# A change to a kernel

A Trainium2 kernel in raw Bass for eight cores. Each change is traced through the code before it is run; then its result is given, and at the end why.

## The inputs

From the reference program:

~~~python
kernel_name = 'mk_recurrent_d1_jaxref_1024_19e06c'
def setup_inputs(seed: int = 0):
    np.random.seed(seed)
    _w = jnp.asarray
    def _L0_attn_setup():
        import jax, jax.numpy as jnp
        import numpy as np
        EMBED_DIM = 1024
        NUM_HEADS = 16
        CONTEXT = 250
        MAX_PERIOD = 10000.0
        HEAD_DIM = EMBED_DIM // NUM_HEADS
        def _apply_rope(q, k):
            B, H, T, D = q.shape
            ds = jnp.arange(D // 2, dtype=jnp.float32)
            freqs = jnp.exp(ds * (-np.log(MAX_PERIOD) * 2.0 / D))
            ts = jnp.arange(T, dtype=jnp.float32)
            ang = ts[:, None] * freqs[None, :]
            cos = jnp.cos(ang)
            sin = jnp.sin(ang)
            def rot(x):
                xr = x.reshape(B, H, T, D // 2, 2)
                xa, xb = (xr[..., 0], xr[..., 1])
                ya = xa * cos - xb * sin
                yb = xa * sin + xb * cos
                return jnp.stack([ya, yb], axis=-1).reshape(B, H, T, D)
            return (rot(q), rot(k))
        key = jax.random.key(seed)
        k1, k2, k3 = jax.random.split(key, 3)
        B, T = (2, 2048)
        query = jax.random.normal(k1, (B, T, EMBED_DIM), jnp.float32)
        in_proj_w = jax.random.normal(k2, (3 * EMBED_DIM, EMBED_DIM), jnp.float32) * EMBED_DIM ** (-0.5)
        out_proj_w = jax.random.normal(k3, (EMBED_DIM, EMBED_DIM), jnp.float32) * EMBED_DIM ** (-0.5)
        return {'query': query, 'in_proj_w': in_proj_w, 'out_proj_w': out_proj_w}
    _L0_attn_in = _L0_attn_setup()
    def _L0_ffn_setup():
        import jax, jax.numpy as jnp
        import numpy as np
        import math
        D_IN = 1024
        FEATURES = (4096, 4096, 1024)
        BATCH, SEQ = (8, 2048)
        def _conn_dense(kernel_bool, x):
            w = jnp.where(kernel_bool, jnp.float32(1.0), jnp.float32(-1.0))
            return x @ w
        key = jax.random.key(seed)
        kx, kk0, kk1, kk2 = jax.random.split(key, 4)
        x = jax.random.normal(kx, (BATCH, SEQ, D_IN), dtype=jnp.float32)
        k0 = jax.random.randint(kk0, (2 * D_IN, FEATURES[0]), 0, 2).astype(jnp.bool_)
        k1 = jax.random.randint(kk1, (FEATURES[0], FEATURES[1]), 0, 2).astype(jnp.bool_)
        k2 = jax.random.randint(kk2, (FEATURES[1], FEATURES[2]), 0, 2).astype(jnp.bool_)
        s0 = jnp.asarray(1.0 / math.sqrt(2 * D_IN), dtype=jnp.float32)
        s1 = jnp.asarray(1.0 / math.sqrt(FEATURES[0]), dtype=jnp.float32)
        s2 = jnp.asarray(1.0 / math.sqrt(FEATURES[1]), dtype=jnp.float32)
        return {'x': x, 'k0': k0, 'k1': k1, 'k2': k2, 's0': s0, 's1': s1, 's2': s2}
    _L0_ffn_in = _L0_ffn_setup()
    _d = {
        "L0_attn_query": _L0_attn_in["query"],
        "L0_attn_in_proj_w": _L0_attn_in["in_proj_w"],
        "L0_attn_out_proj_w": _L0_attn_in["out_proj_w"],
        "L0_ffn_k0": _L0_ffn_in["k0"],
        "L0_ffn_k1": _L0_ffn_in["k1"],
        "L0_ffn_k2": _L0_ffn_in["k2"],
        "L0_ffn_s0": _L0_ffn_in["s0"],
        "L0_ffn_s1": _L0_ffn_in["s1"],
        "L0_ffn_s2": _L0_ffn_in["s2"],
    }
    _x0 = _d["L0_attn_query"]
    _d["L0_attn_query"] = jax.random.normal(jax.random.fold_in(jax.random.key(seed), 1), (8, 2048, 1024), dtype=_x0.dtype)
    del _x0
    return _d
~~~

## The kernel

This version passes the check below. Parts that the changes do not touch are left out, as marked.

~~~python
import numpy as np
import ml_dtypes
import concourse.bass as bass
import concourse.mybir as mybir
from concourse.bass_utils import run_bass_kernel_spmd
F32 = mybir.dt.float32
F16 = mybir.dt.float16
BF16 = mybir.dt.bfloat16
F8 = mybir.dt.float8e4
U8 = mybir.dt.uint8
U16 = mybir.dt.uint16
U32 = mybir.dt.uint32
AF = mybir.ActivationFunctionType
ALU = mybir.AluOpType
T_SEQ = 2048
DM = 1024
NB = 4
NEG_BIG = -1.0e30
H2_SCALE = 2.0 ** -10
F1_ORDER = [1, 6, 2, 7, 5, 4, 3]
FT_ORDER = [1, 2, 6, 7, 4, 5, 3]
FT_OUT = {2: "c11", 4: "c21", 5: "c22", 3: "c12"}
QUAD_OF = {"c11": "a11", "c21": "a21", "c22": "a22", "c12": "a12"}
F2_ORDERS = [[1, 2, 5, 6, 7, 4, 3]] + [[1, 5, 2, 6, 7, 4, 3]] * (NB - 2) + [[1, 5, 6, 7, 4, 3, 2]]
OUTPUTS = [["c11", "c22", "c21", "c12"]] * (NB - 1) + [["c22", "c21", "c12", "c11"]]
OUTPUT_OF = {2: "c11", 7: "c22", 4: "c21", 3: "c12"}
QUAD = dict(a11=0, a21=1, a12=2, a22=3, s2=4, s3=5, s4=6)
LEFT = {1: "a11", 2: "a12", 3: "s4", 4: "a22", 5: "a21", 6: "s2", 7: "s3"}
BANK = {1: 0, 2: 0, 6: 1, 7: 1, 4: 1, 5: 2, 3: 2}
RAW = {1: 0, 2: 2, 3: 3}
TSUM = {5: 0, 6: 1, 7: 2, 4: 3}
FIRST_F = 8
ROUNDS = ["f q f k f".split()] * 2 + ["f q f k f v".split()] * 4 + ["f q f v k f v".split(), "f q v f k f v".split()]
LN_SLOT = [4, 17, 30, 43]
WP_ORDER = [("qk", 0), ("qk", 1), ("v", 0), ("v", 1), ("qk", 2), ("qk", 3), ("qk", 4), ("qk", 5), ("qk", 6),
            ("v", 2), ("v", 3), ("qk", 7)]
WP_CASTS = {-1: 2, 0: 3, 1: 5, 2: 6, 3: 7, 4: 8, 5: 9, 6: 12, 7: 12}
KEPT0 = 8
WO_TILE = [0, 2, 3, 1]
OP_BEFORE = [{2: [0], 3: [1], 7: [2], 8: [3], 10: [4], 11: [5], 12: [6], 13: [7]}] * (NB - 1)
OP_BEFORE += [{2: [0], 3: [1], 8: [2], 9: [3], 10: [4], 11: [5], 12: [6], 13: [7]}]
def out_tile(b, n):
    th, fh = {"c11": (0, 0), "c22": (1, 1), "c21": (1, 0), "c12": (0, 1)}[OUTPUTS[b][n // 2]]
    return 2 * th + n % 2, fh
def build_nc():
    nc = bass.Bass("TRN2", target_bir_lowering=False, dynamic_dma_scratch_size=4096)
    dx = nc.dram_tensor("x", [T_SEQ, DM], F32, kind="ExternalInput")
    dwp = nc.dram_tensor("wp", [16, 128, 2048], F32, kind="ExternalInput")
    dk0a = nc.dram_tensor("k0a", [8, 128, 4096], U8, kind="ExternalInput")
    dk0b = nc.dram_tensor("k0b", [8, 128, 4096], U8, kind="ExternalInput")
    dk1 = nc.dram_tensor("k1", [8, 4, 128, 4096], U8, kind="ExternalInput")
    dk2 = nc.dram_tensor("k2", [4, 2, 128, 4096], U8, kind="ExternalInput")
    dmask = nc.dram_tensor("c_mask", [128, 384], F32, kind="ExternalInput")
    dsc = nc.dram_tensor("sc", [128, 3], F32, kind="ExternalInput")
    dident = nc.dram_tensor("c_ident", [128, 128], F16, kind="ExternalInput")
    dcos = nc.dram_tensor("c_cos", [128, T_SEQ], F32, kind="ExternalInput")
    dsin = nc.dram_tensor("c_sin", [128, T_SEQ], F32, kind="ExternalInput")
    dout = nc.dram_tensor("out", [T_SEQ, DM], F32, kind="ExternalOutput")
    dw0 = nc.dram_tensor("w0s", [8, 128, 4096], U8, kind="Internal")
    dw1 = nc.dram_tensor("w1s", [8, 4, 128, 4096], U8, kind="Internal")
    dw2 = nc.dram_tensor("w2s", [4, 2, 128, 4096], U8, kind="Internal")
    dwb = nc.dram_tensor("wps", [16, 128, 2048], BF16, kind="Internal")
    def sbuf(name, shape, dtype):
        return nc.alloc_sbuf_tensor(name, shape, dtype)
    def at(name, shape, dtype, base, off):
        return nc.alloc_sbuf_tensor_at(name, shape, dtype, offset=nc.lookup_mloc(base).addr + off)
    xn = sbuf("xn", [128, 8 * 512], F16)
    h1 = sbuf("h1", [128, 7 * 4096], F16)
    h2 = sbuf("h2", [128, 4 * 4096], F16)
# ... lines 70 to 77 left out
    xr = sbuf("xr", [128, 1024], F16)
# ... lines 79 to 81 left out
    s1h = [at(f"s1h_{i}", [128, 512], F16, s1[i], 0) for i in range(2)]
    s2h = [at(f"s2h_{i}", [128, 512], F16, s2[i], 0) for i in range(2)]
    s3h = [at(f"s3h_{i}", [128, 512], F16, s3[i], 0) for i in range(2)]
# ... lines 85 to 98 left out
    Pb = [at(f"P{i}", [128, 1536], F16, att, 6144 + i * 3072) for i in range(2)]
    PT = [at(f"PT{i}", [128, 3072], F16, att, 12288 + i * 6144) for i in range(2)]
# ... lines 101 to 106 left out
    ps = [nc.alloc_psum_tensor(f"ps{i}", [128, 512], F32) for i in range(8)]
    def sem(name):
        return nc.alloc_semaphore(name)
# ... lines 110 to 131 left out
    s_pt = [[sem(f"dma_probT{i}_{h}") for h in range(2)] for i in range(2)]
    s_xT = sem("dma_xT")
    s_hT = {q: [sem(f"dma_h2T_{q}_{c}") for c in range(2)] for q in ("c11", "c21", "c22", "c12")}
# ... lines 135 to 139 left out
    p_av = sem("pe_av")
# ... lines 141 to 144 left out
    a_c11 = sem("act_c11")
    a_r22 = sem("act_c22")
    a_r21 = sem("act_c21")
    a_r12 = sem("act_c12")
# ... lines 149 to 169 left out
    v_xn = sem("dve_ln_norm")
# ... lines 171 to 188 left out
    v_p = sem("dve_prob")
# ... lines 190 to 193 left out
    for i in range(16):
        swmask += [2 * i + 1, 2 * i]
    def wg(b, g):
        return 10 * b + g
    def wg2(b, c):
        return 10 * b + 8 + c
    def f1_done(b, g, m):
        return 7 * wg(b, g) + F1_ORDER.index(m) + 1
    def ft_done(b, G, m, c):
        return 70 * b + 14 * G + 2 * FT_ORDER.index(m) + c + 1
    def ft_unit(t):
        G, u = divmod(t, 14)
        return G, FT_ORDER[u // 2], u % 2
    def ft_bank(G, m, c):
        return 2 * ((G + (m in (6, 7, 4))) % 2) + c
    def av_bank(b, c):
        if b == 0:
            return 7
        G, u = divmod(6 * c + 9, 14)
        return ft_bank(G, 1 if 4 <= u < 10 else 6, 1)
    def hT_done(b, G, q, c):
        return s_hT[q][c], 16 * (4 * (b - 1) + G + 1)
    def score_bank(b, j, hh):
        return (4 if b else 3) + 2 * j + hh
    def f2_done(b, c, m):
        return 7 * wg2(b, 0) + 2 * F2_ORDERS[b].index(m) + c + 1
    ring = {}
    ring_loads = [0] * 8
    def ring_add(key, slot):
        ring_loads[slot] += 1
        ring[key] = (slot, ring_loads[slot])
# ... lines 225 to 237 left out
        for G in range(4):
# ... lines 239 to 246 left out
    def ring_wait(e, key):
        slot, count = ring[key]
        e.wait_ge(s_F[slot], 16 * count)
    def ring_tile(key):
        return ringF[ring[key][0]]
    conv_no = {}
    for b in range(1, NB):
        for G in range(4):
# ... lines 255 to 262 left out
    def wp_tile(kind, j):
        return j % 2 if kind == "qk" else 2 + j % 2
    def wp_row(kind, j):
        return {"qk": j, "v": 8 + j, "wo": 12 + j}[kind]
# ... lines 267 to 286 left out
    def cast_no(b, n):
        return 12 * b + n + 1
    def phase_a():
        f = v = 0
        for r in range(-1, 8):
            for kind in ROUNDS[r] if r >= 0 else ["f"] * FIRST_F:
                yield kind, r, f if kind == "f" else v if kind == "v" else r
                f += kind == "f"
                v += kind == "v"
    def x3_tile(g):
        return first[0] if g == 0 else ringP[g % 2]
    def x2_tile(g):
        return first[1] if g == 0 else ringP[2]
    def y_tile(g):
        return first[2] if g == 0 else ringP[3]
    def quad(h, name):
        return h[:, QUAD[name] * 4096:(QUAD[name] + 1) * 4096]
    def first_col(b, i):
        return max(0, 2 - i) * 128 if b == 0 else 0
    def silu_sem(b, n):
        return {"c11": a_c11, "c22": a_r22, "c21": a_r21, "c12": a_r12}[OUTPUTS[b][n // 2]], wg2(b, n % 2) + 1
    def pt_done(b, s):
        c, h = divmod(s, 2)
        return s_pt[c % 2][h], 16 * (4 * b + c // 2 + 1)
    def ring_key_free(key):
        kind = key[0]
# ... lines 313 to 341 left out
    with nc.Block() as block:
        @block.sync
        def _(e):
            held = {}
            def load(key, src):
                slot, _n = ring[key]
                for s, val in held.get(slot, []):
                    e.wait_ge(s, val)
                e.dma_start(ringF[slot][:], src).then_inc(s_F[slot], 16)
                held[slot] = ring_key_free(key)
            def load_seq(n):
                key = ring_seq[n]
                if key[0] == "d":
                    if key[1] == 1:
                        e.wait_ge(s_dst[key[2] % 4], 16 * 2)
                    load(key, dw0.ap()[key[2]])
                elif key[0] == "f1":
                    _k, b, g, m = key
                    if m in RAW:
                        load(key, dk1.ap()[g, RAW[m]])
                    else:
                        load(key, dw1.ap()[g, TSUM[m]])
                else:
                    _k, b, m, i = key
                    if m in RAW:
                        load(key, dk2.ap()[RAW[m], i])
                    else:
                        load(key, dw2.ap()[TSUM[m], i])
            def load_r(g, qi):
                load(("r", g, qi), dk1.ap()[g, qi])
            def prob_transpose(b, s):
                c, h = divmod(s, 2)
                e.wait_ge(v_p, 32 * b + 2 * s + 2)
                if 8 * b + c >= 2:
                    e.wait_ge(p_av, 8 * b + c - 1)
                dst = PT[c % 2][:, h * 1536:(h + 1) * 1536].rearrange("p (n t) -> p n t", n=12)
                e.dma_start_transpose(dst, Pb[s % 2][:]).then_inc(s_pt[c % 2][h], 16)
            def h2_transpose(b, t):
                G, m, c = ft_unit(t)
                if m not in FT_OUT:
                    return
                q = FT_OUT[m]
                w_no = wg(b, 2 * G + c)
                e.wait_ge({"c11": a_c11, "c21": a_r21, "c22": a_r22, "c12": a_r12}[q], w_no + 1)
                src = {"c11": s3h, "c21": s1h, "c22": s3h, "c12": s2h}[q][c]
                dst = quad(h2, QUAD_OF[q]).rearrange("p (k n) -> p k n", k=16)
                e.dma_start_transpose(dst[:, 4 * G:4 * G + 4, c * 128:c * 128 + 128], src[:]).then_inc(s_hT[q][c], 16)
            def xn_transpose(t):
                e.wait_ge(v_xn, t + 1)
                j = t % 4
                dst = xn[:].rearrange("p (c n) -> p c n", c=8)[:, :, j * 128:(j + 1) * 128]
                e.dma_start_transpose(dst, xr[:]).then_inc(s_xT, 16)
            def load_q(b, kind, j):
                t = WO_TILE[j] if kind == "wo" else wp_tile(kind, j)
                if kind == "qk":
                    if j >= 2:
                        e.wait_ge(p_qk, 16 * b + 2 * (j - 2) + 2)
                    else:
                        e.wait_ge(p_op, 8 * b - (0 if j else 2))
                elif kind == "v":
                    if j >= 2:
                        e.wait_ge(p_v, 8 * b + 4)
                    else:
                        e.wait_ge(p_op, 8 * b - (0 if j else 2))
                elif t == 0:
                    e.wait_ge(p_qk, 16 * b + 14)
                elif t == 1:
                    e.wait_ge(p_qk, 16 * b + 16)
                else:
                    e.wait_ge(p_v, 8 * b + 8)
                if b == 1 or b == 2 and kind != "wo":
                    e.wait_ge(s_pst[t], 16 * p_seen[(b, kind, j)])
                if b == 2:
                    e.wait_ge(s_pst[t], 16 * p_stores[t])
                e.dma_start(ringP[t][:].bitcast(BF16), dwb.ap()[wp_row(kind, j)]).then_inc(s_Q[t], 16)
            def load_tables(b):
                if b:
                    e.wait_ge(a_av, 8 * b)
                cols = slice(b * 512, (b + 1) * 512)
                e.dma_start(cosb[:], dcos.ap()[:, cols]).then_inc(s_tab, 16)
                e.dma_start(sinb[:], dsin.ap()[:, cols]).then_inc(s_tab, 16)
# ... lines 423 to 434 left out
                    e.dma_start(mask[:], dmask.ap()).then_inc(s_mask, 16)
            for g in range(2):
                for qi in (3, 1, 0, 2):
                    load_r(g, qi)
            k2_seq = list(K2_SLOT)
            k2_at = {43: [0], 47: [1], 48: [2], 49: [3], 50: [4], 54: [5], 55: [6], 56: [7]}
            for b in range(NB):
                base = 78 * (b - 1)
                if b:
                    load_seq(base + 8)
                    load_seq(base + 9)
                    for r in range(8):
                        if r in (1, 2, 3, 5, 6, 7):
                            load_seq(base + 8 + [0, 2, 3, 4, 0, 5, 6, 7][r])
                        if b >= 2 and r < 6 or 4 <= r < 6:
                            load_q(b, "qk", r + 2)
                        if r == 5:
                            load_q(b, "v", 2)
                            load_q(b, "v", 3)
                    for j in range(4):
                        load_q(b, "wo", j)
                for t in range(58 if b else 57):
                    g, pos = divmod(t, 7)
                    if b:
                        if t >= 2:
                            h2_transpose(b, t - 2)
                            if t % 2 == 0:
                                load_seq(base + 14 + t)
                                load_seq(base + 15 + t)
                    elif g < 8:
                        if pos == 1 and g + 2 < 8:
                            load_r(g + 2, 0)
                        elif pos == 5 and g + 2 < 8:
                            load_r(g + 2, 1)
                        elif pos == 6 and g + 2 < 8:
                            load_r(g + 2, 2)
                        elif pos == 0 and 1 <= g < 7:
                            load_r(g + 1, 3)
                    if t % 3 == 0 and 1 <= t // 3 <= 16:
                        prob_transpose(b, t // 3 - 1)
                    for j in range(4):
                        if b + 1 < NB and t == LN_SLOT[j] + 4:
                            xn_transpose(4 * (b + 1) + j)
                    if b == 0:
                        for i in k2_at.get(t, []):
                            load(("k2",) + k2_seq[i], dk2.ap()[k2_seq[i][0], k2_seq[i][1]])
                if b + 1 < NB:
                    load_tables(b + 1)
                if b == 0:
                    for n in range(8):
                        load_seq(n)
                    e.wait_ge(s_t2, 16 * 8)
                    for i in range(2):
                        e.wait_ge(s_t1[i], 16 * 4)
                        e.wait_ge(s_t3[i], 16 * 4)
                        e.wait_ge(s_t4[i], 16 * 4)
                    e.wait_ge(s_w2, 16 * 4)
                else:
                    for pos in range(7):
                        if b + 1 < NB and pos == 5:
                            load_q(b + 1, "qk", 0)
                            load_q(b + 1, "v", 0)
                        if b + 1 < NB and pos == 6:
                            load_q(b + 1, "qk", 1)
                            load_q(b + 1, "v", 1)
                        for n in (base + 72 + 2 * pos, base + 73 + 2 * pos):
                            if n < len(ring_seq):
                                load_seq(n)
            for n in range(8):
                tt, fh = out_tile(NB - 1, n)
                e.wait_ge(v_out, 8 * (NB - 1) + n + 1)
                rows = slice((NB - 1) * 512 + tt * 128, (NB - 1) * 512 + (tt + 1) * 128)
                e.dma_start(dout.ap()[rows, fh * 512:fh * 512 + 512], ob[n % 4][:]).then_inc(s_fin[n % 4], 16)
            for i in range(4):
                e.wait_ge(s_out[i], 16 * 2 * (NB - 1))
                e.wait_ge(s_fin[i], 16 * 2)
        @block.gpsimd
        def _(e):
            for i in range(2):
                e.memset(Pb[i][:], 0.0).then_inc(g_set, 1)
            e.memset(eps[:], 1e-5).then_inc(g_set, 1)
            def load_stage(b, n):
                kind, j = WP_ORDER[n]
                if n >= 4:
                    e.wait_ge(a_cast, cast_no(b, n - 4))
                elif b:
                    m = [1, 5, 2, 4][n]
                    e.wait_ge(p_w, f2_done(0, 1, m))
                    e.wait_ge(v_h2, 4 if n >= 2 else 3)
                elif n >= 2:
                    e.wait_ge(v_xn, 2 * (n - 1))
                e.dma_start(stage[n % 4][:], dwp.ap()[wp_row(kind, j)]).then_inc(s_stage[n % 4], 16)
            def store_p(b, n):
                kind, j = WP_ORDER[n]
                t = wp_tile(kind, j)
                e.wait_ge(a_cast, cast_no(b, n))
                e.dma_start(dwb.ap()[wp_row(kind, j)], ringP[t][:].bitcast(BF16)).then_inc(s_pst[t], 16)
# ... lines 532 to 544 left out
            def load_x(t):
                if t > 4:
                    e.wait_ge(v_xn, t)
                e.dma_start(xb[:], dx.ap()[t * 128:(t + 1) * 128, :]).then_inc(s_x, 16)
            def load_wo(j):
# ... lines 550 to 562 left out
            def store_w2(w, i):
# ... lines 564 to 573 left out
                else:
                    e.wait_ge(a_t4w, i + 1)
                    e.dma_start(dw2.ap()[3, i], ring_tile(("k2", 2, i))[:]).then_inc(s_w2b, 16)
                    return
                e.dma_start(dw2.ap()[w, i], src[:, i * 2048:(i + 1) * 2048].bitcast(U8)).then_inc(s, 16)
            def load_ob(b, n):
                tt, fh = out_tile(b, n)
# ... lines 581 to 591 left out
            def store_out(b, n):
                tt, fh = out_tile(b, n)
                e.wait_ge(v_out, 8 * b + n + 1)
                rows = slice(b * 512 + tt * 128, b * 512 + (tt + 1) * 128)
                e.dma_start(dout.ap()[rows, fh * 512:fh * 512 + 512], ob[n % 4][:]).then_inc(s_out[n % 4], 16)
# ... lines 597 to 669 left out
        def _(e):
            bank_free = {}
            def wait_bank(bk):
                if bk in bank_free:
                    e.wait_ge(*bank_free[bk])
            def ln_transposes(t):
                bk = 7 - t % 2
                e.wait_ge(v_xn, t + 1)
                if t >= 2:
                    e.wait_ge(a_xT, t - 1)
                src = xr0 if t % 2 else xr
                for c in range(8):
                    ins = e.transpose(ps[bk][:].bitcast(F16)[:, c * 128:(c + 1) * 128],
                                      src[:, c * 128:(c + 1) * 128], ident[:])
                ins.then_inc(p_xT, 1)
                bank_free[bk] = (a_xT, t + 1)
# ... lines 686 to 702 left out
            def wait_p(b, kind, j):
                n = WP_ORDER.index((kind, j)) if kind != "wo" else 0
                if kind == "wo" and b == 0:
                    e.wait_ge(s_P[WO_TILE[j]], 16)
                elif kind != "wo" and (b == 0 or b == 1 and n < KEPT0):
                    e.wait_ge(a_cast, cast_no(b, n))
                else:
                    t = WO_TILE[j] if kind == "wo" else wp_tile(kind, j)
                    e.wait_ge(s_Q[t], 16 * q_count[(b, kind, j)])
            def qk_unit(b, g, isk):
                bk = 3 + isk
                wait_bank(bk)
                wait_p(b, "qk", g)
                w = ringP[wp_tile("qk", g)][:].bitcast(BF16)
                for kc in range(8):
                    col = (isk * 8 + kc) * 128
                    ins = e.matmul(ps[bk][:], w[:, col:col + 128], xn[:, kc * 512:kc * 512 + 512],
                                   start=kc == 0, stop=kc == 7)
                ins.then_inc(p_qk, 1)
                bank_free[bk] = (v_rope, 16 * b + 2 * g + isk + 1)
            def v_unit(b, g):
                half, tt = divmod(g, 4)
                bk = 5 + g % 2
                wait_bank(bk)
                wait_p(b, "v", 2 * half)
                wait_p(b, "v", 2 * half + 1)
                for kc in range(8):
                    w = ringP[wp_tile("v", 2 * half + kc // 4)][:].bitcast(BF16)
                    ins = e.matmul(ps[bk][:], xn[:, kc * 512 + tt * 128:kc * 512 + tt * 128 + 128],
                                   w[:, kc % 4 * 512:kc % 4 * 512 + 512], start=kc == 0, stop=kc == 7)
                ins.then_inc(p_v, 1)
                bank_free[bk] = (a_v, 8 * b + g + 1)
# ... lines 735 to 751 left out
            def attend(b, c):
# ... lines 753 to 758 left out
                for i in range(4):
                    f = first_col(b, i)
                    for o in range(f, 384, 128):
                        kt = 4 * b + i - 2 + o // 128
                        for hh in range(2):
                            h = 2 * c + hh
                            blk = (i * 2 + hh) * 384 + o
                            ins = e.matmul(ps[bk][hh * 64:hh * 64 + 64, i * 128:(i + 1) * 128],
                                           vv[kt % 6][:, h * 64:h * 64 + 64],
                                           PT[c % 2][:, blk:blk + 128], start=o == f, stop=o == 256)
                ins.then_inc(p_av, 1)
                bank_free[bk] = (a_av, 8 * b + c + 1)
            def unit(b, t):
# ... lines 772 to 854 left out
            def product2(b, c, m):
# ... lines 856 to 859 left out
                if b and m in (1, 2, 4):
                    e.wait_ge(*hT_done(b, 3, {1: "c11", 2: "c12", 4: "c22"}[m], c))
                if c == 0:
                    if b == 0 and m == 1:
                        e.wait_ge(a_c11, wg(b, 7) + 1)
                    elif b == 0 and m == 2:
                        e.wait_ge(a_r12, wg(b, 7) + 1)
                    elif b == 0 and m == 4:
                        e.wait_ge(a_r22, wg(b, 7) + 1)
                    elif m in (5, 6, 7, 3):
                        e.wait_ge(v_h2, 4 * b + {5: 1, 6: 2, 7: 3, 3: 4}[m])
# ... lines 871 to 929 left out
            for b in range(NB):
                if b == 0:
                    e.wait_ge(a_xT, 4)
                else:
                    e.wait_ge(s_xT, 16 * 4 * b)
                for kind, _r, j in phase_a():
                    if kind == "f":
# ... lines 937 to 956 left out
        def _(e):
            def ln_inv(t):
                o = 16 * (t % 2)
                e.wait_ge(v_stat, t + 1)
                e.activation(lnst[:, o + 14:o + 15], lnst[:, o + 13:o + 14], AF.Ln, bias=eps[:]).then_inc(a_ln, 1)
                e.wait_ge(a_ln, t + 1)
                e.activation(lnst[:, o + 15:o + 16], lnst[:, o + 14:o + 15], AF.Exp, scale=-0.5).then_inc(a_inv, 1)
            def ln_evict(t):
                e.wait_ge(p_xT, t + 1)
                dst = xn[:].rearrange("p (c n) -> p c n", c=8)[:, :, t * 128:(t + 1) * 128]
                src = ps[7 - t % 2][:].bitcast(F16).rearrange("p (c n) -> p c n", c=8)
                e.copy(dst, src).then_inc(a_xT, 1)
            def cast(b, n):
                kind, j = WP_ORDER[n]
# ... lines 971 to 982 left out
            def f0_evict(b, g, u):
                k = 4 * g + u
                kh, fc = divmod(u, 2)
                e.wait_ge(p_f0, 32 * b + k + 1)
                dst = h1[:, 0:16384].rearrange("p (kh th kc n) -> p kh th kc n", kh=2, th=2, kc=16)[:, kh, :, 2 * g + fc]
                e.activation(dst, ps[k % 3][:].rearrange("p (th n) -> p th n", th=2), AF.Relu,
                             scale=sg[:, 0:1]).then_inc(a_f0, 1)
            def exps(b, s, j):
                i = 2 * (s % 2) + j
                n = 32 * b + 2 * s + j
                f = first_col(b, i)
                if j == 0 and 16 * b + s >= 2:
                    e.wait_ge(*(pt_done(b, s - 2) if s >= 2 else pt_done(b - 1, s + 14)))
                for hh in range(2):
                    e.wait_ge(v_ttr, 2 * n + hh + 1)
                    dst = Pb[s % 2][:, (2 * j + hh) * 384 + f:(2 * j + hh) * 384 + 384]
                    src = Tb[n % 2][:, hh * 384 + f:hh * 384 + 384]
                    col = 2 * (n % 4) + hh
                    e.activation(dst, src, AF.Exp, bias=mng[:, col:col + 1], scale=-1.0,
                                 accum_out=sums[:, col:col + 1]).then_inc(a_exp, 1)
            def av_evict(b, c):
                e.wait_ge(p_av, 8 * b + c + 1)
                e.copy(qT[:, c * 512:(c + 1) * 512], ps[av_bank(b, c)][:]).then_inc(a_av, 1)
            def h2_part(name, g):
                return quad(h2, name)[:, g * 512:(g + 1) * 512]
            def ft_evict(b, t):
                G, m, c = ft_unit(t)
                w_no = wg(b, 2 * G + c)
                if m == 1:
                    e.wait_ge(p_w, ft_done(b, G, 1, c))
                    e.wait_ge(a_r21, w_no - 1)
                    if G:
                        e.wait_ge(*hT_done(b, G - 1, "c21", c))
                    e.copy(s1[c][:], ps[ft_bank(G, 1, c)][:]).then_inc(a_s1, 1)
                elif m == 2:
                    e.wait_ge(p_w, ft_done(b, G, 2, c))
                    if G:
                        e.wait_ge(*hT_done(b, G - 1, "c22", c))
                    e.activation(s3h[c][:], ps[ft_bank(G, 2, c)][:], AF.Relu, scale=sg[:, 1:2]).then_inc(a_c11, 1)
                elif m == 4:
                    e.wait_ge(d_c21, w_no + 1)
                    e.activation(s1h[c][:], s1[c][:], AF.Relu, scale=sg[:, 1:2]).then_inc(a_r21, 1)
                elif m == 5:
                    e.wait_ge(d_c22, w_no + 1)
                    e.activation(s3h[c][:], s3[c][:], AF.Relu, scale=sg[:, 1:2]).then_inc(a_r22, 1)
                elif m == 3:
                    e.wait_ge(d_c12, w_no + 1)
                    e.activation(s2h[c][:], s2[c][:], AF.Relu, scale=sg[:, 1:2]).then_inc(a_r12, 1)
            def f1_evict(b, g, m):
                w_no = wg(b, g)
                par = w_no % 2
                if m == 1:
                    e.wait_ge(p_w, f1_done(b, g, 1))
                    if w_no >= 2:
                        e.wait_ge(a_r21, w_no - 1)
                    e.copy(s1[par][:], ps[0][:]).then_inc(a_s1, 1)
                elif m == 2:
                    e.wait_ge(p_w, f1_done(b, g, 2))
                    e.activation(h2_part("a11", g), ps[0][:], AF.Relu, scale=sg[:, 1:2]).then_inc(a_c11, 1)
                elif m == 5:
                    e.wait_ge(d_c22, w_no + 1)
                    e.activation(h2_part("a22", g), s3[par][:], AF.Relu, scale=sg[:, 1:2]).then_inc(a_r22, 1)
                elif m == 4:
                    e.wait_ge(d_c21, w_no + 1)
                    e.activation(h2_part("a21", g), s1[par][:], AF.Relu, scale=sg[:, 1:2]).then_inc(a_r21, 1)
                elif m == 3:
                    e.wait_ge(d_c12, w_no + 1)
                    e.activation(h2_part("a12", g), s2[par][:], AF.Relu, scale=sg[:, 1:2]).then_inc(a_r12, 1)
            def t_cast(g, which, half):
                cols = slice(half * 2048, half * 2048 + 2048)
                if which == 2:
                    t, s, bias, scale = x2_tile(g), a_t2, 3.0, -2.0
                else:
                    t, s, bias, scale = ring_tile(("r", g, 2)), a_t4, -4.0, 2.0
                e.wait_ge(v_x4, g + 1)
                e.activation(t[:, cols].bitcast(F8), t[:, cols], AF.Copy, bias=bias, scale=scale,
                             saturate=False).then_inc(s, 1)
            def silu(b, m, c, src):
                n = 2 * OUTPUTS[b].index(OUTPUT_OF[m]) + c
                gn = 8 * b + n
                if gn >= 2:
                    e.wait_ge(v_out, gn - 1)
                s, _v = silu_sem(b, n)
                e.activation(gb[n % 2][:], src, AF.Silu, scale=fin[:]).then_inc(s, 1)
            def w2_cast(which, i):
                if which == 2:
                    w, s, bias, scale = quad(h1, "s4")[:, i * 2048:(i + 1) * 2048].bitcast(U8), a_t2w, 3.0, -2.0
                else:
                    w, s, bias, scale = ring_tile(("k2", 2, i))[:], a_t4w, -4.0, 2.0
                e.wait_ge(v_x4w, i + 1)
                e.activation(w.bitcast(F8), w, AF.Copy, bias=bias, scale=scale, saturate=False).then_inc(s, 1)
# ... lines 1074 to 1080 left out
            for b in range(NB):
                done = 0
                for kind, r, j in phase_a():
                    if kind == "f":
                        f0_evict(b, j // 4, j % 4)
                    if kind == "v":
                        e.wait_ge(p_v, 8 * b + j + 1)
                        half, tt = divmod(j, 4)
                        e.copy(vv[(4 * b + tt) % 6][:, half * 512:half * 512 + 512],
                               ps[5 + j % 2][:]).then_inc(a_v, 1)
                    if done < min(WP_CASTS[r], 12 if b == 0 else KEPT0 if b == 1 else 0) and (r >= 0 or j >= 4):
                        cast(b, done)
                        done += 1
                if b == 0:
                    t_cast(0, 2, 0)
                    t_cast(0, 2, 1)
                for t in range(57):
                    if t and b:
                        ft_evict(b, t - 1)
                    elif t:
                        f1_evict(b, (t - 1) // 7, F1_ORDER[(t - 1) % 7])
                    g, pos = divmod(t, 7)
                    s, r = divmod(t, 3)
                    if s < 16 and r < 2:
                        exps(b, s, r)
                    if t % 6 == 3 and t >= 9:
                        av_evict(b, (t - 9) // 6)
                    for j in range(4):
                        if b + 1 < NB and t == LN_SLOT[j] + 1:
                            ln_inv(4 * (b + 1) + j)
                    if b == 0 and g < 8:
                        if pos < 2:
                            t_cast(g, 4, pos)
                        elif g + 1 < 8:
                            if pos in (4, 5):
                                t_cast(g + 1, 2, pos - 4)
                for k in range(14):
                    m, c = F2_ORDERS[b][k // 2], k % 2
                    w_no = wg2(b, c)
                    if m == 1:
                        e.wait_ge(p_w, f2_done(b, c, 1))
                        e.wait_ge(a_r21, w_no - 1)
                        if b:
                            e.wait_ge(*hT_done(b, 3, "c21", c))
                        e.copy(s1[c][:], ps[3 * c][:]).then_inc(a_s1, 1)
                    elif m == 2:
                        e.wait_ge(p_w, f2_done(b, c, 2))
# ... lines 1128 to 1140 left out
        def _(e):
            own = 0
            def mark(ins):
                nonlocal own
                ins.then_inc(v_own, 1)
                own += 1
            def settle():
                e.wait_ge(v_own, own)
            def ln_stat(t, buf, dma, count):
                o = 16 * (t % 2)
                e.wait_ge(dma, count)
                if t >= 2:
                    e.wait_ge(a_inv, t - 1)
                mark(e.bn_stats(lnst[:, o:o + 6], buf[:, 0:512]))
                mark(e.bn_stats(lnst[:, o + 6:o + 12], buf[:, 512:1024]))
                settle()
                e.bn_aggr(lnst[:, o + 12:o + 14], lnst[:, o:o + 12]).then_inc(v_stat, 1)
            def ln_norm(t, buf):
                o = 16 * (t % 2)
                e.wait_ge(a_inv, t + 1)
                dst = xr
                if t < 4:
                    if t >= 2:
                        e.wait_ge(p_xT, t - 1)
                    if t % 2:
                        dst = xr0
                elif t == 4:
                    e.wait_ge(p_xT, 4)
                else:
                    e.wait_ge(s_xT, 16 * (t - 4))
                e.tensor_scalar(dst[:], buf[:], lnst[:, o + 12:o + 13], lnst[:, o + 15:o + 16],
                                op0=ALU.subtract, op1=ALU.mult).then_inc(v_xn, 1)
            def diff(dst, plus2, minus, done):
                mark(e.tensor_tensor(dst.bitcast(U16), plus2.bitcast(U16), minus.bitcast(U16), op=ALU.subtract))
                settle()
                e.tensor_scalar(dst.bitcast(U32), dst.bitcast(U32), 6, None,
                                op0=ALU.logical_shift_left).then_inc(done, 1)
            def or2(t):
                mark(e.tensor_scalar(t.bitcast(U32), t.bitcast(U32), 0x02020202, None, op0=ALU.bitwise_or))
                settle()
            def conv0(g):
                ring_wait(e, ("a", g))
                ring_wait(e, ("b", g))
                a = ring_tile(("a", g))[:]
                b2 = ring_tile(("b", g))[:]
                or2(b2)
                diff(a, b2, a, v_d0)
            def signs(dst, src, done):
                e.tensor_scalar(dst, src, 7, 0xB8B8B8B8, op0=ALU.logical_shift_left,
                                op1=ALU.bitwise_xor).then_inc(done, 1)
            def conv(key):
                if key not in conv_no:
                    return
                ring_wait(e, key)
                w = ring_tile(key)[:].bitcast(U32)
                signs(w, w, v_conv)
# ... lines 1197 to 1252 left out
            def rope(b, g, isk):
# ... lines 1254 to 1264 left out
                settle()
                e.tensor_add(dst, tr[:], sw[:]).then_inc(v_rope, 1)
            def h1_sums(b, g):
                cols = slice(g * 512, (g + 1) * 512)
# ... lines 1269 to 1280 left out
            def h2_sums(part, b):
# ... lines 1282 to 1285 left out
                def done(m):
                    return ft_done(b, 3, m, 1) if b else f1_done(b, 7, m)
                if b == 0:
                    for s in (a_c11, a_r21, a_r22):
                        e.wait_ge(s, wg(b, 6 + part // 3) + 1)
                else:
                    for q in ("c11", "c21", "c22"):
# ... lines 1293 to 1304 left out
                else:
# ... lines 1306 to 1311 left out
                    if b == 0:
                        e.wait_ge(a_r12, wg(b, 7) + 1)
                    else:
                        for c in range(2):
                            e.wait_ge(*hT_done(b, 3, "c12", c))
                    e.wait_ge(p_w, done(4))
                    e.tensor_sub(t4, t2, a12).then_inc(v_h2, 1)
            def ft_combine(b, t):
                G, m, c = ft_unit(t)
                if m in (6, 7, 4, 5, 3):
                    if m == 6 and G:
                        e.wait_ge(*hT_done(b, G - 1, "c12", c))
                    elif m == 7:
                        e.wait_ge(*hT_done(b, G, "c11", c))
                    bank = ft_bank(G, m, c)
                    combine(b, wg(b, 2 * G + c), m, bank - {6: 1, 7: 1, 4: 1, 5: 2, 3: 2}[m], ft_done(b, G, m, c))
            def combine(b, w_no, m, bk, done):
                par = w_no % 2
                e.wait_ge(p_w, done)
                if m == 6:
                    e.wait_ge(a_s1, w_no + 1)
                    if w_no >= 2:
                        e.wait_ge(a_r12, w_no - 1)
                    e.tensor_add(s2[par][:], s1[par][:], ps[bk + 1][:]).then_inc(d_s2, 1)
                elif m == 7:
                    if w_no >= 2:
                        e.wait_ge(a_r22, w_no - 1)
                    e.tensor_add(s3[par][:], s1[par][:], ps[bk + 1][:]).then_inc(d_s3, 1)
                elif m == 5:
# ... lines 1341 to 1359 left out
            def scale_p(b, s, j):
# ... lines 1361 to 1367 left out
                for hh in range(2):
                    pr = Pb[s % 2][:, (2 * j + hh) * 384 + f:(2 * j + hh) * 384 + 384]
                    col = 2 * (n % 4) + hh
                    ins = e.tensor_scalar_mul(pr, pr, rec[:, col:col + 1])
                ins.then_inc(v_p, 1)
            def finish(b, n):
                gn = 8 * b + n
                s, val = silu_sem(b, n)
                e.wait_ge(s, val)
                e.wait_ge(p_op, gn + 1)
                e.tensor_mul(gb[n % 2][:], gb[n % 2][:], ps[6 + n % 2][:]).then_inc(v_mul, 1)
                e.wait_ge(s_ob[n % 4], 16 * (2 * b + n // 4 + 1))
                e.wait_ge(v_mul, gn + 1)
                e.tensor_add(ob[n % 4][:], gb[n % 2][:], ob[n % 4][:]).then_inc(v_out, 1)
            def w2_raw(qi, i, area, m):
                e.wait_ge(p_w, f1_done(0, 7, m))
                ring_wait(e, ("k2", qi, i))
                return e.tensor_scalar(quad(h1, area)[:, i * 2048:(i + 1) * 2048].bitcast(U32),
                                       ring_tile(("k2", qi, i))[:].bitcast(U32), 7, 0xB8B8B8B8,
                                       op0=ALU.logical_shift_left, op1=ALU.bitwise_xor)
            def w2_t1(i):
                r11, r12 = ring_tile(("k2", 0, i))[:], ring_tile(("k2", 1, i))[:]
                ring_wait(e, ("k2", 1, i))
                e.wait_ge(v_b2, 1)
                or2(r12)
                mark(e.tensor_tensor(r11.bitcast(U16), r12.bitcast(U16), r11.bitcast(U16), op=ALU.subtract))
                settle()
                e.wait_ge(p_w, f1_done(0, 7, 7))
                e.tensor_scalar(quad(h1, "s3")[:, i * 2048:(i + 1) * 2048].bitcast(U32), r11.bitcast(U32), 6, None,
                                op0=ALU.logical_shift_left).then_inc(v_t1w, 1)
            def w2_x(i):
                r11, r12, r21, r22 = [ring_tile(("k2", qi, i))[:] for qi in range(4)]
                x2 = quad(h1, "s4")[:, i * 2048:(i + 1) * 2048]
                ring_wait(e, ("k2", 3, i))
                e.wait_ge(p_w, f1_done(0, 7, 3))
                mark(e.tensor_tensor(x2.bitcast(U16), r11.bitcast(U16), r22.bitcast(U16), op=ALU.subtract))
                settle()
                e.wait_ge(v_b2, 2 + i)
                e.tensor_tensor(r21.bitcast(U16), r21.bitcast(U16), x2.bitcast(U16), op=ALU.add).then_inc(v_x4w, 1)
            def w2_t3(i):
                r12, r22 = ring_tile(("k2", 1, i))[:], ring_tile(("k2", 3, i))[:]
                mark(e.tensor_tensor(r12.bitcast(U16), r12.bitcast(U16), r22.bitcast(U16), op=ALU.subtract))
                settle()
                e.tensor_scalar(r12.bitcast(U32), r12.bitcast(U32), 6, None,
                                op0=ALU.logical_shift_left).then_inc(v_t3w, 1)
                e.wait_ge(v_x4w, i + 1)
                signs(r22.bitcast(U32), r22.bitcast(U32), v_r22w)
# ... lines 1415 to 1432 left out
            for b in range(NB):
# ... lines 1434 to 1517 left out
                for k in range(14):
                    m, c = F2_ORDERS[b][k // 2], k % 2
                    w_no = wg2(b, c)
                    if m == 6:
                        if b:
                            e.wait_ge(*hT_done(b, 3, "c12", c))
                        combine(b, w_no, 6, 3 * c, f2_done(b, c, 6))
                    elif m == 7:
                        if b:
                            e.wait_ge(*hT_done(b, 3, "c22", c))
                        combine(b, w_no, 7, 3 * c, f2_done(b, c, 7))
                        combine(b, w_no, 5, 3 * c, f2_done(b, c, 5))
# ... lines 1530 to 1548 left out
    def k0_layout(k):
        return np.ascontiguousarray(
            k.reshape(8, 128, 2, 8, 2, 128).transpose(3, 1, 2, 4, 0, 5).reshape(8, 128, 4096))
# ... lines 1552 to 1572 left out
def kernel(L0_attn_query, L0_attn_in_proj_w, L0_attn_out_proj_w,
           L0_ffn_k0, L0_ffn_k1, L0_ffn_k2, L0_ffn_s0, L0_ffn_s1, L0_ffn_s2):
    x, shared = _prep(L0_attn_query, L0_attn_in_proj_w, L0_attn_out_proj_w,
                      L0_ffn_k0, L0_ffn_k1, L0_ffn_k2,
                      L0_ffn_s0, L0_ffn_s1, L0_ffn_s2)
    nc = build_nc()
    in_maps = [dict(shared, x=np.ascontiguousarray(x[c])) for c in range(8)]
    res = run_bass_kernel_spmd(nc, in_maps, core_ids=list(range(8)))
    return np.stack([np.asarray(r["out"], np.float32) for r in res.results],
                    axis=0)
~~~

## The check

Each version is built for the chip and then run in the instruction-level simulator with its race detector on. The run must end, and the outputs must be finite and agree with the reference within bounds. A version can fail by a data race, a semaphore race, a deadlock, NaN or inf, wrong values, a read of memory that it has not written, or a refusal by the build. The simulator fills memory that was never written with NaN and refuses most reads of bytes that still belong to an earlier tile.

## Change 1, to the kernel above

~~~diff
--- before.py
+++ after.py
@@ -369,28 +369,6 @@
                         load(key, dw2.ap()[TSUM[m], i])
             def load_r(g, qi):
                 load(("r", g, qi), dk1.ap()[g, qi])
-            def prob_transpose(b, s):
-                c, h = divmod(s, 2)
-                e.wait_ge(v_p, 32 * b + 2 * s + 2)
-                if 8 * b + c >= 2:
-                    e.wait_ge(p_av, 8 * b + c - 1)
-                dst = PT[c % 2][:, h * 1536:(h + 1) * 1536].rearrange("p (n t) -> p n t", n=12)
-                e.dma_start_transpose(dst, Pb[s % 2][:]).then_inc(s_pt[c % 2][h], 16)
-            def h2_transpose(b, t):
-                G, m, c = ft_unit(t)
-                if m not in FT_OUT:
-                    return
-                q = FT_OUT[m]
-                w_no = wg(b, 2 * G + c)
-                e.wait_ge({"c11": a_c11, "c21": a_r21, "c22": a_r22, "c12": a_r12}[q], w_no + 1)
-                src = {"c11": s3h, "c21": s1h, "c22": s3h, "c12": s2h}[q][c]
-                dst = quad(h2, QUAD_OF[q]).rearrange("p (k n) -> p k n", k=16)
-                e.dma_start_transpose(dst[:, 4 * G:4 * G + 4, c * 128:c * 128 + 128], src[:]).then_inc(s_hT[q][c], 16)
-            def xn_transpose(t):
-                e.wait_ge(v_xn, t + 1)
-                j = t % 4
-                dst = xn[:].rearrange("p (c n) -> p c n", c=8)[:, :, j * 128:(j + 1) * 128]
-                e.dma_start_transpose(dst, xr[:]).then_inc(s_xT, 16)
             def load_q(b, kind, j):
                 t = WO_TILE[j] if kind == "wo" else wp_tile(kind, j)
                 if kind == "qk":
@@ -453,14 +431,12 @@
                             load_q(b, "v", 3)
                     for j in range(4):
                         load_q(b, "wo", j)
-                for t in range(58 if b else 57):
+                for t in range(57):
                     g, pos = divmod(t, 7)
                     if b:
-                        if t >= 2:
-                            h2_transpose(b, t - 2)
-                            if t % 2 == 0:
-                                load_seq(base + 14 + t)
-                                load_seq(base + 15 + t)
+                        if t >= 2 and t % 2 == 0:
+                            load_seq(base + 14 + t)
+                            load_seq(base + 15 + t)
                     elif g < 8:
                         if pos == 1 and g + 2 < 8:
                             load_r(g + 2, 0)
@@ -470,11 +446,6 @@
                             load_r(g + 2, 2)
                         elif pos == 0 and 1 <= g < 7:
                             load_r(g + 1, 3)
-                    if t % 3 == 0 and 1 <= t // 3 <= 16:
-                        prob_transpose(b, t // 3 - 1)
-                    for j in range(4):
-                        if b + 1 < NB and t == LN_SLOT[j] + 4:
-                            xn_transpose(4 * (b + 1) + j)
                     if b == 0:
                         for i in k2_at.get(t, []):
                             load(("k2",) + k2_seq[i], dk2.ap()[k2_seq[i][0], k2_seq[i][1]])
@@ -1028,6 +999,28 @@
                 elif m == 3:
                     e.wait_ge(d_c12, w_no + 1)
                     e.activation(s2h[c][:], s2[c][:], AF.Relu, scale=sg[:, 1:2]).then_inc(a_r12, 1)
+            def prob_transpose(b, s):
+                c, h = divmod(s, 2)
+                e.wait_ge(v_p, 32 * b + 2 * s + 2)
+                if 8 * b + c >= 2:
+                    e.wait_ge(p_av, 8 * b + c - 1)
+                dst = PT[c % 2][:, h * 1536:(h + 1) * 1536].rearrange("p (n t) -> p n t", n=12)
+                e.dma_start_transpose(dst, Pb[s % 2][:]).then_inc(s_pt[c % 2][h], 16)
+            def h2_transpose(b, t):
+                G, m, c = ft_unit(t)
+                if m not in FT_OUT:
+                    return
+                q = FT_OUT[m]
+                w_no = wg(b, 2 * G + c)
+                e.wait_ge({"c11": a_c11, "c21": a_r21, "c22": a_r22, "c12": a_r12}[q], w_no + 1)
+                src = {"c11": s3h, "c21": s1h, "c22": s3h, "c12": s2h}[q][c]
+                dst = quad(h2, QUAD_OF[q]).rearrange("p (k n) -> p k n", k=16)
+                e.dma_start_transpose(dst[:, 4 * G:4 * G + 4, c * 128:c * 128 + 128], src[:]).then_inc(s_hT[q][c], 16)
+            def xn_transpose(t):
+                e.wait_ge(v_xn, t + 1)
+                j = t % 4
+                dst = xn[:].rearrange("p (c n) -> p c n", c=8)[:, :, j * 128:(j + 1) * 128]
+                e.dma_start_transpose(dst, xr[:]).then_inc(s_xT, 16)
             def f1_evict(b, g, m):
                 w_no = wg(b, g)
                 par = w_no % 2
@@ -1101,6 +1094,13 @@
                         f1_evict(b, (t - 1) // 7, F1_ORDER[(t - 1) % 7])
                     g, pos = divmod(t, 7)
                     s, r = divmod(t, 3)
+                    if t and b:
+                        h2_transpose(b, t - 1)
+                    if r == 0 and 1 <= s <= 16:
+                        prob_transpose(b, s - 1)
+                    for j in range(4):
+                        if b + 1 < NB and t == LN_SLOT[j] + 4:
+                            xn_transpose(4 * (b + 1) + j)
                     if s < 16 and r < 2:
                         exps(b, s, r)
                     if t % 6 == 3 and t >= 9:
~~~

### Trace

1. Hunks in order.
 - Hunk 1 deletes `prob_transpose`, `h2_transpose` and `xn_transpose` from the sync block. They touch PT, Pb, h2, s1h/s2h/s3h, xn, xr and the semaphores s_pt, s_hT, s_xT, with waits on v_p, p_av, the a_* family and v_xn.
 - Hunk 2 makes the sync loop `range(57)` for all b and drops the h2 call, keeping the two `load_seq` at even t >= 2.
 - Hunk 3 drops the prob and xn calls from sync.
 - Hunk 4 defines the three functions, unchanged in text, in the block that holds `ft_evict` and `f1_evict` (ScalarE).
 - Hunk 5 calls them in the ScalarE loop after the evict of slot t and before `exps`: `h2_transpose(b, t - 1)`, `prob_transpose(b, s - 1)`, `xn_transpose`.

2. Legality. The Trainium skill's DMA page says a plain DMA transpose is HWDGE only, from SP or ACT, so ACT may issue it. Dtypes stay F16 and shapes are unchanged. PT, Pb, ring and semaphore names live in `build_nc`, and the functions are defined before the loop. `e` in them is now the ScalarE handle. `s, r = divmod(t, 3)` precedes its new use.

3. Trip counts.
 - Sync `load_seq`: the old loop ran t to 57 with even t from 2 to 56; the new one runs t to 56, the same even values. No load is lost.
 - h2: old units t-2 for t = 2..57 are 0..55. New units t-1 for t = 1..56 are 0..55. `ft_unit(55)` gives G=3, u=13, m=3, c=1, the last one.
 - prob: t = 3, 6, .., 48 gives s = 0..15 both before and after.
 - xn: slots 8, 21, 34, 47 for b = 0..2. All counts agree.

4. Are two transposing streams in flight on different queues now? The same skill page warns that this silently corrupts both. All three kinds left the sync block together, and the only `dma_start_transpose` lines printed are the three now on ACT. One stream remains.

5. Source of `h2_transpose`. ACT's own write `e.activation(s3h[c][:], ...).then_inc(a_c11, 1)` comes just before, and a DMA issue could pass an unfinished activation. `e.wait_ge({...}[q], w_no + 1)` waits for that write's completion. For b=1, unit 2 (G=0, m=2, c=0), w_no=10 and a_c11 must reach 11. Batch 0 gave ten (eight in F1, two in product2, as `wg` counts), so this evict is the eleventh. Unit 55: w_no = 10+7 = 17, a_r12 >= 18, satisfied by the m=3 evict just issued. The wait always refers to an instruction ahead of it on the same queue, so it cannot block for ever.

6. Reuse of s1/s2/s3. Next writers wait: m=1 on `hT_done(b, G - 1, "c21", c)`, m=2 on c22, `ft_combine` m=6 on c12 and m=7 on c11 of the same G. For G=1, ACT's m=1 is unit 14, slot 15. The c21 transposes are units 8 and 9, issued in slots 9 and 10 on the same queue, earlier. For m=7 (units 6, 7) DVE needs c11 from units 2, 3, issued in ACT slots 3 and 4. The order is consistent. Two increments of one s_hT never overlap either, since a source is rewritten only after the previous count.

7. h2 destination. Could a transpose of batch b overwrite h2 while batch b-1's product2 reads it? The evict it waits for has waited on `p_w` at `ft_done(b, ...)`, which follows product2 on PE, and matmuls complete in order. Closed by `e.wait_ge(p_w, ft_done(b, G, 2, c))` and its siblings.

8. `prob_transpose` waits `v_p >= 32*b + 2*s + 2`. With b=0, s=0 at t=3: v_p >= 2, needing exps(0,0,0) at t=0 and exps(0,0,1) at t=1. Both are ahead of it on ACT. Middle: t=24, s=7, v_p >= 16, exps at t = 21, 22. Last: t=48, s=15, exps at 45, 46. `exps(b, s, 0)` in the same slot waits `pt_done(b, s - 2)`, issued one trip earlier at 3(s-1). For b=1, s=0 it waits pt_done(0,14): 16*4 on s_pt[1][0], issued at t=45 of batch 0. Pb is therefore not overwritten under a transpose.

9. Can ACT blocking at t=3s deadlock with DVE? ACT now waits for `scale_p(b, s-1, 1)` before exps(b,s,0). A cycle needs DVE to demand, before that scale, something ACT issues later. The evict of unit t-1 stands before the new calls, and combine's printed waits (a_s1, a_r12, a_r22) refer to earlier evicts. A `rowmax` ahead of the scale could reuse a Tb buffer (two of them) only after an exps two steps earlier; exps(s-1,·) are already issued. In batch 0 the casts sit at the end of a slot, but the DVE loop is left out, as are the bodies of `scale_p` and `rowmax`. No cycle follows from the printed lines.

10. The p_av wait: t=6c+3 (h=0) needs p_av >= 8b+c-1, attend of c-2, whose evict `av_evict` stands at t = 6(c-2)+9 = 6c-3, already passed on ACT. For c=0, b=1 it needs 7 and batch 0 evicted all eight by t=51. This wait is met on arrival. It also protects PT[c%2] and orders successive s_pt increments.

11. `attend(c)` needs s_pt of s=2c and 2c+1, issued at ACT slots 6c+3 and 6c+6. ACT waits for attend c only at 6c+9. No inversion there.

12. `xn_transpose`: slot LN_SLOT+4 waits v_xn >= t+1. `ln_inv` is on ACT at LN_SLOT+1, three slots earlier, so ln_norm's input a_inv is available. ln_norm(5) waits `s_xT, 16 * (t - 4)` = 16, from the transpose at slot 8, while its own transpose is at slot 21. ln_norm(4) waits p_xT 4. The DVE slot of ln_norm is left out; the printed waits give no cycle.

13. xn destination. For b >= 1 sync used to wait p_v through `load_q` wo. On ACT, phase_a's last v copy waits `p_v >= 8*b + 8`. In the last round "f q v f k f v" that v unit follows the last k unit on PE, so all xn reads are finished. Batch 0 has the same wait.

14. Waits removed from sync: v_p, p_av, a_*, v_xn. Do loads lean on them? `load` waits `held[slot]`; `load_q` waits p_qk, p_v, p_op and s_pst; `load_tables(b)` waits `a_av, 8 * b`; scratch reads wait s_dst, s_t1..s_t4 and s_w2. Each carries its own wait, though `ring_key_free` is partly left out. Sync only becomes freer, so it adds no cycle.

15. Weighing. No fault was found. The riskiest new access is ACT's wait on v_p ahead of later exps and casts; its prerequisites, exps at 3(s-1) and 3(s-1)+1, are earlier on the same queue. Memory order is closed by `e.wait_ge(*hT_done(...))`, `pt_done` and p_av. The forecast is a pass, with a leftover chance of a deadlock through the unseen DVE slots.

Verdict before the run: it passes the check (chance of passing: 82 in 100).

### Result

The version passed the check. It also gave the right result on a Trainium2 chip.

## Why change 1 passed

A near version failed with a data race:

~~~text
RaceCondition: Serialization hazard (transpose DMA then transpose DMA): the earlier instruction completes at semaphore $159 >= 80 and engine Activation has only waited for $159 >= 64 when the current instruction issues; two descriptor streams (different issuing engines or SWDGE queues) may have crossbar transposes in flight at the same time. On trn2 both complete with status ok while whole source rows can land in the wrong columns of both destinations. Make that engine wait for the value the earlier instruction completes at, its full completion count: a smaller count, or waiting only until the earlier instruction has issued, is not enough.
Earlier instruction:
[cut]
~~~

From that version to this one (the hunks that bear on the fault; 3 others are left out):

~~~diff
--- before.py
+++ after.py
@@ -459,9 +447,4 @@
                         elif pos == 0 and 1 <= g < 7:
                             load_r(g + 1, 3)
-                    if t % 3 == 0 and 1 <= t // 3 <= 16:
-                        prob_transpose(b, t // 3 - 1)
-                    for j in range(4):
-                        if b + 1 < NB and t == LN_SLOT[j] + 4:
-                            xn_transpose(4 * (b + 1) + j)
                     if b == 0:
                         for i in k2_at.get(t, []):
@@ -1100,8 +1095,13 @@
                     g, pos = divmod(t, 7)
                     s, r = divmod(t, 3)
+                    if t and b:
+                        h2_transpose(b, t - 1)
+                    if r == 0 and 1 <= s <= 16:
+                        prob_transpose(b, s - 1)
+                    for j in range(4):
+                        if b + 1 < NB and t == LN_SLOT[j] + 4:
+                            xn_transpose(4 * (b + 1) + j)
                     if s < 16 and r < 2:
                         exps(b, s, r)
-                    if t and b:
-                        h2_transpose(b, t - 1)
                     if t % 6 == 3 and t >= 9:
                         av_evict(b, (t - 9) // 6)
~~~

The easiest place to break is the rule that two descriptor streams must not have crossbar transposes in flight together unless the later one has waited for the earlier one's full count. Both the message and the Trainium skill's DMA page state it. This version needs no such wait. `if t and b: h2_transpose(b, t - 1)`, `prob_transpose(b, s - 1)` and `xn_transpose(4 * (b + 1) + j)` all issue from ScalarE, and no printed sync line still transposes, so there is one stream. The kernel before the change was safe in the same way, with all three on sync.

The near version had moved only `h2_transpose` to ScalarE. Sync kept the other two. The message has Activation at 64 on a semaphore whose earlier transpose completes at 80. The likely pair is `prob_transpose(1, 0)`, for which `pt_done` gives 16 * (4 + 0 + 1) = 80, and an h2 transpose of batch 1. ScalarE had waited for 64 on that semaphore at `exps(0, 14, 0)`, and waits for 80 only at `exps(1, 2, 0)`, at t = 6, while the first h2 transpose comes at t = 3. The message does not name the semaphore.

Moving the other two calls removes the second stream. The waits each transpose needs moved along inside the functions. On a chip the near version was not run.

The trace in hindsight. Step 4 decided it: "One stream remains", with all three functions moved together. Two steps misstate a detail without changing their conclusions. Step 13 quotes "f q f v k f v" as the last round, but that is the round before it; the last entry of `ROUNDS` is "f q v f k f v", whose final v unit also follows its k unit. Step 9 says the body of `scale_p` is left out, though its closing lines, down to `ins.then_inc(v_p, 1)`, are printed. The pass settles the doubt left in step 9, that ScalarE's wait on `v_p` might close a cycle through DVE slots whose order is left out: the run ended. Step 9's remark on `rowmax` and the Tb buffers was a guess, since no printed line shows a `rowmax` and the first lines of `scale_p` are left out. Step 11 rests on the partly left-out `attend`, step 12 on the left-out DVE slot of `ln_norm`, step 13 on the left-out part of PE's loop, and step 14 in part on `ring_key_free`.

To carry over. When DMA transposes move from one issuing engine to another, list every remaining transpose by engine: either all sit on one queue, or the later stream must wait for the earlier one's full completion count.
